# A change to a kernel

A Trainium2 kernel in raw Bass. Each change is traced through the code before it is run; then its result is given, and at the end why.

## The inputs

The reference program's inputs, by name, type and shape:

~~~text
x: float32 [8, 128, 512]
ctx_4096: float32 [8, 128, 512]
mask_BxSxS2_bk0: bool [8, 128, 128]
L0_attn_up_w: float32 [128, 512]
L0_attn_gate_w: float32 [128, 512]
L0_attn_local_point: float32 [128]
L0_attn_local_approx_output: float32 [512, 128]
L0_attn_fuse_weight: float32 [512, 128, 6]
L0_attn_discount_factor: float32 [6]
L0_attn_ffn_gate_w: float32 [1248, 512]
L0_attn_ffn_up_w: float32 [1248, 512]
L0_attn_ffn_down_w: float32 [512, 1248]
L0_xattn_position_bias: float32 [32, 128, 128]
L0_xattn_ln_weight: float32 [512]
L0_xattn_w_q: float32 [4096, 512]
L0_xattn_w_k: float32 [4096, 512]
L0_xattn_w_v: float32 [4096, 512]
L0_xattn_w_out: float32 [512, 4096]
L0_ffn_Wg: float32 [1376, 512]
L0_ffn_Wu: float32 [1376, 512]
L0_ffn_Wd: float32 [512, 1376]
L0_ffn_ag: float32 [1376]
L0_ffn_au: float32 [1376]
L0_ffn_ad: float32 [512]
~~~

## The kernel

This version passes the check below. Parts that the changes do not touch are left out, as marked.

~~~python
import itertools
from contextlib import ExitStack
import concourse.bass as bass
from concourse import mybir
P = 128
F32 = mybir.dt.float32
F32R = mybir.dt.float32r
BF16 = mybir.dt.bfloat16
U8 = mybir.dt.uint8
U32 = mybir.dt.uint32
I32 = mybir.dt.int32
ALU = mybir.AluOpType
ACT = mybir.ActivationFunctionType
AX_X = mybir.AxisListType.X
BATCH, SEQ, D = 8, 128, 512
HALVES = 2
HB = BATCH // HALVES
N = HB * SEQ
C = D // P
TT = N // P
HEADS = 32
GH = 4
# ... lines 23 to 33 left out
A30, T30 = HALVES * A1, HALVES * T1
POLY_STEPS = 3 + ORDERS
LAST_T = T30 + HALVES * F3 - 1
HN = HALVES * HEADS
PART_END = {0: T1 - 1, 1: T30 - 1, 5: T30 + F3 - 1, 6: LAST_T}
FEW = P // HB
LEAD_K, LEAD_T = 7, 6
RING = 2 * GH
# ... lines 42 to 49 stand in the diff
    return n % BLOCK + (0, 0, BLOCK, BLOCK)[n // BLOCK]
def shared(n):
    return n // BLOCK % 2 == 0
def shared_count(n):
    return min(n + 1, BLOCK) + min(max(n + 1 - 2 * BLOCK, 0), BLOCK)
def keys_in(n):
    return 3 if n < LEAD_K and n % 2 == 1 else 1
HALF_OF_PART = (0, 1, 0, 1, 0, 1, 0)
NORMALISED = (0, 1, 3, 4, 5)
ATTENDED = {2: BLOCK, 3: 3 * BLOCK, 4: HN}
# ... lines 60 to 71 left out
def decoder_kernel(nc, xT, ctxT, ctxF, x_tok, mask, consts, ad, a1, b1, ax, wqn, wvh, bx, bias, biasF, w3, out):
    with ExitStack() as ctx:
        def sb(name, shape, dt=F32):
            return ctx.enter_context(nc.sbuf_tensor(name, shape, dt))
        def two(name, shape, dt=F32):
            return [sb(f"{name}{i}", shape, dt) for i in range(2)]
        def sem(name):
            return ctx.enter_context(nc.semaphore(name))
        with ExitStack() as sharing:
            u_lo = [sharing.enter_context(nc.sbuf_tensor(f"u_lo{i}", [P, D], F32R)) for i in range(2)]
        a_raw, a_hi, a_lo = two("a_raw", [P, 2 * C * P]), two("a_hi", [P, 2, C, P], F32R), two("a_lo", [P, 2, C, P], F32R)
        b_raw, b_hi, b_lo = two("b_raw", [P, D]), two("b_hi", [P, D], F32R), two("b_lo", [P, D], F32R)
        with ExitStack() as early:
            def first(name, shape, dt=F32):
                return early.enter_context(nc.sbuf_tensor(name, shape, dt))
# ... lines 87 to 92 left out
        wq, wv = two("wq", [P, D]), two("wv", [P, D])
# ... lines 94 to 113 left out
        wv_hi, wv_lo = [t[:] for t in b_hi], [t[:] for t in b_lo]
# ... lines 115 to 121 left out
        prob_t = two("prob_t", [P, N])
# ... lines 123 to 126 left out
        with ExitStack() as sharing:
            p_hi = [sharing.enter_context(nc.sbuf_tensor(f"p_hi{i}", [P, P], F32R)) for i in range(2)]
# ... lines 129 to 138 left out
        resid = sb("resid", [P, HALVES * TT, D])
        normed = sb("normed", [P, TT, D])
# ... lines 141 to 153 left out
        bank = [ctx.enter_context(nc.psum_tensor(f"bank{i}", [P, 512], F32)) for i in range(4)]
        acc = [ctx.enter_context(nc.psum_tensor(f"acc{t}", [P, D], F32)) for t in range(TT)]
# ... lines 156 to 163 left out
        wk_hi_ok, wk_lo_ok, wv_hi_ok, wv_lo_ok = sem("wk_hi_ok"), sem("wk_lo_ok"), sem("wv_hi_ok"), sem("wv_lo_ok")
        kept_k_ok, kept_v_ok = sem("kept_k_ok"), sem("kept_v_ok")
# ... lines 166 to 170 left out
        feat_hi_ok, feat_lo_ok = sem("feat_hi_ok"), sem("feat_lo_ok")
# ... lines 172 to 174 left out
        score_mm, turned_mm, v_mm = sem("score_mm"), sem("turned_mm"), sem("v_mm")
        k_mm, t_mm, u_mm, out_used = sem("k_mm"), sem("t_mm"), sem("u_mm"), sem("out_used")
# ... lines 177 to 180 left out
        k_ok, t_ok, v_ok, u_ok = sem("k_ok"), sem("t_ok"), sem("v_ok"), sem("u_ok")
        added_ok, neg_max_ok, exp_ok = sem("added_ok"), sem("neg_max_ok"), sem("exp_ok")
        shifted_ok, sum_ok = sem("shifted_ok"), sem("sum_ok")
        inv_ok, prob_ok, turned_ok = sem("inv_ok"), sem("prob_ok"), sem("turned_ok")
# ... lines 185 to 188 left out
        wk_rest_ok, wv_rest_ok = sem("wk_rest_ok"), sem("wv_rest_ok")
        p_hi_ok, p_lo_ok, u_lo_ok = sem("p_hi_ok"), sem("p_lo_ok"), sem("u_lo_ok")
# ... lines 191 to 206 left out
        def _(sp):
# ... lines 208 to 224 left out
            def load_k(n):
                if n == WK_RING - 1:
                    sp.wait_ge(hidden_ok, HALVES * F1)
                if n >= WK_RING:
                    sp.wait_ge(k_mm, n - WK_RING + 1)
                sp.dma_start(wk[n % WK_RING][:], ax[head_of(n)][:, D:]).then_inc(wk_dma[n % WK_RING], 16)
            def load_v(n):
                if n >= 2:
                    sp.wait_ge(v_mm, n - 1)
                sp.dma_start(wv[n % 2][:], wvh[head_of(n)]).then_inc(wv_dma[n % 2], 16)
# ... lines 235 to 285 left out
            for n in range(-LEAD_K, HN):
                if n < 0:
                    load_k(n + LEAD_K + WK_RING)
                if 2 <= n + LEAD_T + 2 < HN:
                    load_q(n + LEAD_T + 2)
# ... lines 291 to 293 left out
                if 0 <= n and WK_RING <= n + LEAD_K + WK_RING < HN:
                    load_k(n + LEAD_K + WK_RING)
# ... lines 296 to 298 left out
                    load_v(n + 2)
                if n == 3 * BLOCK + 2:
                    sp.wait_ge(out_used, 3 * BLOCK)
# ... lines 302 to 308 stand in the diff
            for h in range(HALVES):
                a0, t0 = A30 + h * F3, T30 + h * F3
                def load_step3(f, static_f):
# ... lines 312 to 321 left out
            for t in range(TT - 1):
                sp.wait_ge(last_act_ok, t + 1)
                sp.dma_start(out[0, t], resid[:, t, :]).then_inc(last_out_dma, 16)
            sp.wait_ge(last_ok, 1)
            sp.dma_start(out[0, TT - 1][:P // 2], resid[:P // 2, TT - 1, :]).then_inc(last_out_dma, 16)
            sp.wait_ge(last_out_dma, (TT + 1) * 16)
        @block.gpsimd
        def _(pool):
# ... lines 330 to 365 left out
            def normalise(p):
# ... lines 367 to 373 left out
                if p < 2:
                    for t in range(TT):
                        pool.wait_ge(normed_ok, p * TT + t + 1)
                        pool.tensor_scalar(normed[:, t, :], resid[:, half * TT + t, :], rms_scale[:, t:t + 1], None,
# ... lines 378 to 381 left out
            for h in range(HALVES):
                pool.dma_start(resid[:, h * TT:(h + 1) * TT, :], x_tok[h]).then_inc(resid_dma, 16)
# ... lines 384 to 394 left out
            pool.wait_ge(top_ok, 1)
            pool.partition_all_reduce(piece_all[:, 1:2], piece_all[:, 0:1], P, bass.bass_isa.ReduceOp.max).then_inc(all_ok, 1)
# ... lines 397 to 411 stand in the diff
                x = resid[:, HALF_OF_PART[p] * TT + t, :]
                pool.tensor_tensor(x, normed[:, t, :], x, ALU.add).then_inc(acc_sum, 1)
# ... lines 414 to 417 left out
            for t in range(TT):
                pool.wait_ge(part_ok, t + 1)
                pool.dma_start(out[1, t], resid[:, TT + t, :]).then_inc(out_dma, 16)
# ... lines 421 to 427 left out
        def _(pe):
            def passes(out_ap, w_hi, w_lo, x_hi, x_lo, start, stop):
                products = [(w_hi, x_hi)] + [(w_hi, x_lo)] * (x_lo is not None) + [(w_lo, x_hi)] * (w_lo is not None)
                for k, (w, x) in enumerate(products):
                    mm = pe.matmul(out_ap, w, x, start=start and k == 0, stop=stop and k == len(products) - 1,
                                   skip_group_check=True)
                return mm
            def project(bank_, par, which, half, low=True, last=False):
                x_hi, x_lo = (last_hi, last_lo) if last else (feat_hi, feat_lo)
                for c in range(C):
                    mm = passes(bank_[:], a_hi[par][:, which, c, :], a_lo[par][:, which, c, :] if low else None,
                                x_hi[half][:, c, :], x_lo[half][:, c, :], c == 0, c == C - 1)
                return mm
            def down(m, par, part, first=False, last=False, low=True, tiles=range(TT)):
                pe.wait_ge(b_lo_ok, m + 1)
                pe.wait_ge(tile_lo_ok, m + 1)
                for t in tiles:
                    if first and part > 0:
                        pe.wait_ge(acc_read, (part - 1) * TT + t + 1)
                    rows = slice(t * P, (t + 1) * P)
                    mm = passes(acc[t][:], tile_hi[par][:, rows], tile_lo[par][:, rows], b_hi[par][:],
                                b_lo[par][:] if low else None,
                                first, last)
                    if last and t < TT - 1:
                        mm.then_inc(acc_full, 1)
                if tiles[-1] == TT - 1:
                    mm.then_inc(b_used, 1)
            def transposes(p, c, bank_, src):
                pe.wait_ge(operand_ok, (p + 1) * TT)
                for t in range(TT):
                    mm = pe.transpose(bank_[:, t * P:(t + 1) * P], src[:, t, c * P:(c + 1) * P], ident)
                mm.then_inc(feat_mm, 1)
            def gate(a, par, half, done, low=True, last=False):
                pe.wait_ge(a_lo_ok, a + 2)
                pe.wait_ge(silu_ok, done)
                project(bank[0], par, 0, half, low=low, last=last).then_inc(first_mm, 1)
            def up(par, half, done, low=True, last=False, into=bank[1]):
                pe.wait_ge(hidden_ok, done)
                project(into, par, 1, half, low=low, last=last).then_inc(a_used, 1)
            for h in range(HALVES):
# ... lines 468 to 472 left out
                if h == 0:
# ... lines 474 to 476 left out
                    for c in range(C):
# ... lines 478 to 491 left out
                        mm = pe.matmul(bank[0][:], a_hi[0][:, 0, c, :], feat_lo[0][:, c, :], start=False, stop=(c == C - 1),
                                       skip_group_check=True)
                    mm.then_inc(first_mm, 1)
# ... lines 495 to 527 left out
            down(T30 - 2, (T30 - 2) % 2, h)
            pe.wait_ge(xn_ok, 2)
            transposes(0, 3, bank[3], normed)
            def attention(few):
                def keys(n):
                    half, par, raw = half_of(n), n % 2, n % WK_RING
                    keys_bank = bank[keys_in(n)]
                    pe.wait_ge(wk_dma[raw], 16 * (n // WK_RING + 1))
                    if shared(n):
                        pe.wait_ge(few_lo_ok, 1)
                        if n < POOL_K:
                            pe.wait_ge(wk_lo_ok, n + 1)
                        else:
                            pe.wait_ge(wk_rest_ok, shared_count(n) - POOL_K)
                    if n == 0:
                        pe.wait_ge(hidden_ok, HALVES * F1)
                    elif n == 1:
                        pe.wait_ge(xn_ok, C)
                    else:
# ... lines 547 to 558 stand in the diff
                            mm = passes(keys_bank[:, 0:HALVES * P], wk_hi[par][:, chunk], wk_lo[par][:, chunk],
                                        few_hi[:, c, :], few_lo[:, c, :], c == 0, c == C - 1)
                        else:
# ... lines 562 to 568 stand in the diff
                    pe.wait_ge(wqi_dma[par], 16 * (n // 2 + 1))
                    if n == 0:
                        pe.wait_ge(silu_ok, HALVES * F1)
                    else:
                        pe.wait_ge(t_ok, n)
                    if n == BLOCK:
                        pe.wait_ge(xn_ok, HALVES * C)
                    if shared(n):
                        few_keys = k_ring[:, n % RING, half * P:(half + 1) * P]
# ... lines 578 to 591 stand in the diff
                            pe.wait_ge(few_bias_ok, 2)
                        for k, rows in enumerate((few_bias_hi, few_bias_lo)):
                            pe.matmul(bank[2][:].rearrange("p (b k) -> p b k", b=HB), ident_r[:],
# ... lines 595 to 602 left out
                def group_scores(g, part):
# ... lines 604 to 610 left out
                    for b in range(2 * part, 2 * part + 2):
                        for c in range(C):
                            mm = pe.matmul(bank[2][:, b * P:(b + 1) * P].rearrange("p (k h) -> p h k", h=GH),
                                           xn[half][:, c, b * SEQ:(b + 1) * SEQ], t_ring[g % 2][:, :, c, b, :], start=False, stop=(c == C - 1),
                                           skip_group_check=True)
                    if part == 1:
                        mm.then_inc(score_mm, GH)
                def head_scores(n):
# ... lines 619 to 623 left out
                    add_bias(n, g, j)
                    for b in range(HB):
                        mm = pe.matmul(bank[2][:, b * P:(b + 1) * P], t_ring[g % 2][:, j, b, :, :].rearrange("p b k -> p (b k)"),
# ... lines 627 to 636 stand in the diff
                    else:
                        for b in range(HB):
                            mm = pe.transpose(bank[3][:, b * P:(b + 1) * P], prob[n % 2][:, b, :], ident)
                    mm.then_inc(turned_mm, 1)
                def values(n):
                    half, par = half_of(n), n % 2
                    pe.wait_ge(wv_dma[par], 16 * (n // 2 + 1))
# ... lines 644 to 655 stand in the diff
                    elif shared(n):
                        pe.wait_ge(wv_rest_ok, shared_count(n) - POOL_V)
                    elif few:
                        pe.sem_inc(v_mm, 1)
                        return
                    if few:
                        for c in range(C):
                            chunk = slice(c * P, (c + 1) * P)
                            mm = passes(bank[3][:, 0:HALVES * P], wv_hi[par][:, chunk], wv_lo[par][:, chunk],
                                        few_hi[:, c, :], few_lo[:, c, :], c == 0, c == C - 1)
                    else:
                        for b in range(HB):
                            for c in range(C):
                                mm = pe.matmul(bank[3][:, b * P:(b + 1) * P], ctx_raw[half][:, c * N + b * SEQ:c * N + (b + 1) * SEQ],
                                               wv[par][:, c * P:(c + 1) * P], start=(c == 0), stop=(c == C - 1))
                    mm.then_inc(v_mm, 1)
# ... lines 672 to 677 stand in the diff
                        pe.wait_ge(wo_dma[slot], 16 * (n // WO_RING + 1))
                        if shared(n):
                            few_values = v_sb[par][:, half * P:(half + 1) * P]
                        else:
                            pe.wait_ge(kept_v_ok, shared_count(n - BLOCK))
                            few_values = kept_v[n % BLOCK]
                        mm = pe.matmul(bank[1][:], few_values, wo[slot][:], start=True, stop=True)
                    else:
                        pe.wait_ge(turned_ok, n + 1)
                        for b in range(HB):
                            mm = pe.matmul(bank[1][:, b * P:(b + 1) * P], v_sb[par][:, b * P:(b + 1) * P],
                                           prob_t[par][:, b * P:(b + 1) * P], start=True, stop=True)
                    mm.then_inc(u_mm, 1)
                def weigh(n):
                    part = {0: 2, BLOCK: 3, 3 * BLOCK: 4}.get(n)
                    par, slot, begins, ends = n % 2, n % WO_RING, part is not None, n + 1 in ATTENDED.values()
                    pe.wait_ge(turned_ok, n + 1)
                    pe.wait_ge(u_ok, n + 1)
                    if shared(n):
                        pe.wait_ge(u_lo_ok, shared_count(n))
                        pe.wait_ge(p_hi_ok, shared_count(n))
                        pe.wait_ge(p_lo_ok, shared_count(n))
                    if not few:
                        pe.wait_ge(wo_dma[slot], 16 * (n // WO_RING + 1))
                    if few and shared(n):
                        for k, (weights, values_) in enumerate(((p_hi, u_hi), (p_hi, u_lo), (p_lo, u_hi))):
                            for b in range(HB):
                                if begins and k == 0:
                                    pe.wait_ge(acc_read, (part - 1) * TT + b + 1)
                                rows = slice(b * FEW, (b + 1) * FEW)
                                mm = pe.matmul(acc[b][:], weights[par][rows, :], values_[par][rows, :], start=begins and k == 0,
                                               stop=ends and k == 2, skip_group_check=True)
                                if ends and k == 2 and b < HB - 1:
                                    mm.then_inc(acc_full, 1)
                        mm.then_inc(out_used, 1)
                        return
                    for b in range(HB):
                        if begins:
                            pe.wait_ge(acc_read, (part - 1) * TT + b + 1)
                        if few:
                            rows = slice(b * FEW, (b + 1) * FEW)
                            mm = pe.matmul(acc[b][:], prob_t[par][rows, 0:P], u_sb[par][rows, :], start=begins, stop=ends,
                                           skip_group_check=True)
                        elif shared(n):
                            columns = slice(b * P, (b + 1) * P)
                            pe.matmul(acc[b][:], u_hi[par][:, columns].bitcast(F32), wo[slot][:], start=begins, stop=False,
                                      skip_group_check=True)
                            mm = pe.matmul(acc[b][:], u_lo[par][:, columns].bitcast(F32), wo[slot][:], start=False, stop=ends,
                                           skip_group_check=True)
                        else:
                            mm = pe.matmul(acc[b][:], u_sb[par][:, b * P:(b + 1) * P], wo[slot][:], start=begins, stop=ends,
                                           skip_group_check=True)
                        if ends and b < HB - 1:
# ... lines 731 to 737 stand in the diff
                    else:
                        pe.wait_ge(feat_lo_ok, (p - 2) * C + c)
# ... lines 740 to 745 stand in the diff
                        group_scores(0, n + 2)
                    if 0 <= n + LEAD_T < HN:
                        if n == FEATURES_1 + 1:
# ... lines 749 to 792 stand in the diff
                        gate(A30, A30 % 2, 0, HALVES * F1, last=True)
                    if few and n == UP_30:
                        pe.wait_ge(added_ok, HN)
# ... lines 796 to 803 stand in the diff
                    pe.wait_ge(added_ok, HN)
                    up(A30 % 2, 0, HALVES * F1, last=True, into=bank[2])
                pe.wait_ge(u_ok, HN)
                weigh(HN - 1)
# ... lines 808 to 814 left out
            def last_block(low):
                def step3(f, sf, h, first=False):
                    a, t, done = f + (A30 + h * F3), f + (T30 + h * F3 - 1), f + (HALVES * F1 + h * F3)
                    gate(a, (A30 + h * F3 + sf) % 2, h, done, low=low, last=True)
                    up((A30 + h * F3 + sf) % 2, h, done, low=low, last=True)
                    down(t, (T30 + h * F3 - 1 + sf) % 2, 5 + h, first=first, low=low)
                s0 = HALVES * F1
                gate(A30 + 1, (A30 + 1) % 2, 0, s0 + 1, low=low, last=True)
# ... lines 823 to 837 left out
                pe.wait_ge(feat_lo_ok, C + 1)
                transposes(3, 2, bank[2], x1)
                pe.wait_ge(feat_lo_ok, C + 2)
# ... lines 841 to 843 left out
                pe.wait_ge(feat_lo_ok, 2 * C)
# ... lines 845 to 862 left out
        def _(act):
# ... lines 864 to 866 left out
            def split_a(n, par):
# ... lines 868 to 870 left out
                act.activation(a_hi[par][:].rearrange("p w c k -> p (w c k)"), a_raw[par][:], ACT.Copy).then_inc(a_hi_ok, 1)
            def split_b(m, par):
# ... lines 873 to 875 left out
                act.activation(b_hi[par][:], b_raw[par][:], ACT.Copy).then_inc(b_hi_ok, 1)
# ... lines 877 to 899 left out
            def chunk(p, c, bank_):
                act.wait_ge(feat_mm, p * C + c + 1)
                if p < 2:
                    act.activation(xn[p][:, c, :], bank_[:], ACT.Copy,
                                   scale=const[:, COL_LNW + c:COL_LNW + c + 1]).then_inc(xn_ok, 1)
                else:
                    act.activation(last_hi[p - 2][:, c, :], bank_[:], ACT.Copy).then_inc(feat_hi_ok, 1)
# ... lines 907 to 910 left out
            def split_k(n):
                act.wait_ge(wk_dma[n % WK_RING], 16 * (n // WK_RING + 1))
                if n >= 2:
                    act.wait_ge(k_mm, n - 1)
                act.activation(wk_hi[n % 2], wk[n % WK_RING][:], ACT.Copy).then_inc(wk_hi_ok, 1)
            def split_v(n):
                act.wait_ge(wv_dma[n % 2], 16 * (n // 2 + 1))
                if n >= 2:
                    act.wait_ge(v_mm, n - 1)
                else:
                    act.wait_ge(b_used, T30)
                act.activation(wv_hi[n % 2], wv[n % 2][:], ACT.Copy).then_inc(wv_hi_ok, 1)
# ... lines 923 to 929 left out
            for c in range(C):
                act.wait_ge(chunk_dma[c], 16)
                if c == 1:
                    act.wait_ge(gate_dma, 16)
                    act.activation(a_hi[0][:, 0, 1:, :].rearrange("p c k -> p (c k)"), a_raw[0][:, P:C * P],
                                   ACT.Copy).then_inc(a_hi_ok, 1)
                act.activation(feat_hi[0][:, c, :], stage[:, c * N:(c + 1) * N], ACT.Copy).then_inc(stage_hi_ok, 1)
            act.wait_ge(a_dma[0], 16)
            act.activation(a_hi[0][:, 1].rearrange("p c k -> p (c k)"), a_raw[0][:, C * P:], ACT.Copy).then_inc(a_hi_ok, 1)
# ... lines 939 to 941 left out
            for h in range(HALVES):
# ... lines 943 to 946 left out
                if h == 0:
                    act.wait_ge(ident_set, 2)
                    act.activation(ident_r[:], ident_raw, ACT.Copy).then_inc(ident_ok, 1)
# ... lines 950 to 984 left out
            act.wait_ge(b_lo_ok, T30)
            def copy_keys(n):
                act.wait_ge(k_mm, n + 1)
                if shared(n):
                    other = 1 - half_of(n)
                    if n >= BLOCK:
                        act.wait_ge(t_mm, n - BLOCK + 1)
                    act.activation(kept_k[n % BLOCK], bank[keys_in(n)][:, other * P:(other + 1) * P], ACT.Copy).then_inc(kept_k_ok, 1)
                if n >= RING:
                    act.wait_ge(score_mm, n - RING + 1)
                act.activation(k_ring[:, n % RING, :], bank[keys_in(n)][:], ACT.Copy).then_inc(k_ok, 1)
            def copy_queries(n):
                act.wait_ge(t_mm, n + 1)
                if n >= RING:
                    act.wait_ge(score_mm, n - RING + 1)
                act.activation(t_ring[n // GH % 2][:, n % GH].rearrange("p c b k -> p (c b k)"), bank[0][:], ACT.Copy).then_inc(t_ok, 1)
            def copy_turned(n):
# ... lines 1002 to 1010 stand in the diff
                    act.wait_ge(turned_mm, n - 1)
                act.activation(prob[n % 2][:], score[n % GH][:], ACT.Exp).then_inc(exp_ok, 1)
            def copy_values(n):
                act.wait_ge(v_mm, n + 1)
                if shared(n):
                    other = 1 - half_of(n)
                    if n >= BLOCK:
                        act.wait_ge(u_mm, n - BLOCK + 1)
                    act.activation(kept_v[n % BLOCK], bank[3][:, other * P:(other + 1) * P], ACT.Copy).then_inc(kept_v_ok, 1)
                if n >= 2:
                    act.wait_ge(u_mm, n - 1)
                act.activation(v_sb[n % 2][:], bank[3][:], ACT.Copy).then_inc(v_ok, 1)
            def copy_outer(n):
                act.wait_ge(u_mm, n + 1)
                if n >= 2:
# ... lines 1026 to 1076 stand in the diff
                feed(f + (A30 + h * F3), (A30 + h * F3 + sf) % 2, f + (T30 + h * F3), (T30 + h * F3 + sf) % 2,
                     f + (s0 + h * F3), last_block=True, f=f, split_next=split_next)
            split_b(T30, T30 % 2)
            copy_turned(HN - 1)
            copy_outer(HN - 1)
            act.wait_ge(hidden_ok, s0 + 1)
            tile_from(T30, T30 % 2, hidden[T30 % 2])
# ... lines 1084 to 1090 left out
            a, m, f = A30 + F3 - 1, T30 + F3 - 1, F3 - 1
            chunk(3, 0, bank[2])
            chunk(3, 1, bank[3])
# ... lines 1094 to 1113 left out
            act.dma_start(out[0, TT - 1][P // 2:], resid[P // 2:, TT - 1, :]).then_inc(last_out_dma, 16)
        @block.vector
        def _(dve):
# ... lines 1117 to 1145 left out
            def rest_k(n):
                dve.wait_ge(wk_hi_ok, shared_count(n))
                low(wk_lo[n % 2], wk[n % WK_RING][:], wk_hi[n % 2].bitcast(F32)).then_inc(wk_lo_ok, 1)
            def rest_v(n):
                dve.wait_ge(wv_hi_ok, shared_count(n))
# ... lines 1151 to 1157 stand in the diff
                low(u_lo[n % 2][:], bank[1][:], u_hi[n % 2][:].bitcast(F32)).then_inc(u_lo_ok, 1)
            def few_bias_rests():
                for part in range(2):
# ... lines 1161 to 1183 left out
            def chunk(p, c, bank_):
                dve.wait_ge(feat_hi_ok, (p - 2) * C + c + 1)
                low(last_lo[p - 2][:, c, :], bank_[:], last_hi[p - 2][:, c, :].bitcast(F32)).then_inc(feat_lo_ok, 1)
# ... lines 1187 to 1192 left out
            def residual(p):
                for t in range(TT):
# ... lines 1195 to 1207 left out
                    else:
                        dve.tensor_tensor(normed[:, t, :], acc[t][:], ad_sb[:], ALU.mult).then_inc(acc_read, 1)
# ... lines 1210 to 1216 left out
            def variances(p):
# ... lines 1218 to 1224 left out
                dve.sem_inc(moments_ok, 1)
# ... lines 1226 to 1243 left out
            for h in range(HALVES):
# ... lines 1245 to 1299 left out
                if h == 0:
# ... lines 1301 to 1306 left out
                    for j in range(GH):
                        dve.tensor_scalar(mask_add[j][:], mask_u8, key_scale[:, 0:1], MASKED, ALU.mult, ALU.subtract).then_inc(key_scale_ok, 1)
# ... lines 1309 to 1315 left out
            dve.wait_ge(tile_lo_ok, T30 - 1)
# ... lines 1317 to 1321 left out
            dve.wait_ge(tile_lo_ok, T30)
# ... lines 1323 to 1345 left out
            dve.wait_ge(tile_lo_ok, T30)
            dve.wait_ge(piece_free, SCANS)
            dve.tensor_reduce(piece_all[:, 0:1], piece_top[:], AX_X, ALU.max).then_inc(top_ok, 1)
# ... lines 1349 to 1371 stand in the diff
                    if m % GH == 0:
                        add_mask(m + 1)
                    if m % GH == 1:
                        add_mask(m + 1)
# ... lines 1376 to 1384 stand in the diff
                    variances(1)
                if n == BLOCK + 1:
                    residual(2)
                if n == 3 * BLOCK + 1:
                    residual(3)
                if n == 3 * BLOCK + 2:
                    variances(2)
            s0 = HALVES * F1
            def step3(f, sf, h, split_next=True, after=None):
                feed(f + (A30 + h * F3), (A30 + h * F3 + sf) % 2, f + (T30 + h * F3), (T30 + h * F3 + sf) % 2,
                     f + (s0 + h * F3), last_block=True, f=f, split_next=split_next, after=after)
            split_a(A30 + 1, (A30 + 1) % 2)
            product(A30, s0, T30, T30 % 2, True, 0, second=bank[2])
            split_b(T30, T30 % 2)
            dve.wait_ge(hidden_ok, s0 + 1)
            tile_rest(T30, T30 % 2, hidden[T30 % 2])
# ... lines 1401 to 1424 left out
            last = TT - 1
            for t in range(TT):
# ... lines 1427 to 1430 left out
                dve.tensor_tensor(normed[:, t, :], acc[t][:], ad_sb[:], ALU.mult).then_inc(acc_read, 1)
            x = resid[:, last, :]
            dve.wait_ge(acc_read, 7 * TT)
            dve.tensor_tensor(x, normed[:, last, :], x, ALU.add).then_inc(last_sum, 1)
            def measured(t):
# ... lines 1436 to 1439 left out
                dve.bn_stats(stats[:, t, :], resid[:, t, :]).then_inc(last_stats, 1)
# ... lines 1441 to 1451 left out
            dve.tensor_scalar(x, x, moments[:, last, 0:1], scale[:, last:TT], ALU.subtract, ALU.mult).then_inc(last_ok, 1)
# ... lines 1453 to 1506 left out
~~~

## The check

Each version is built for the chip and then run in the instruction-level simulator with its race detector on. The run must end, and the outputs must be finite and agree with the reference within bounds. A version can fail by a data race, a semaphore race, a deadlock, NaN or inf, wrong values, a read of memory that it has not written, or a refusal by the build. The simulator fills memory that was never written with NaN and refuses most reads of bytes that still belong to an earlier tile.

## Change 1, to the kernel above

~~~diff
--- before.py
+++ after.py
@@ -42,8 +42,9 @@
 BLOCK = HEADS // 2
 WO_RING, WK_RING = 4, 3
 POOL_K, POOL_V = LEAD_K + 2, 2
-FEATURES_1, FEATURES_2 = BLOCK - LEAD_T - 2, HN - LEAD_T
-GATE_30, UP_30 = HN - 3, HN - 2
+FEATURES_1 = BLOCK - LEAD_T - 2
+FEATURES_2 = {HN - 10: 0, HN - 7: 1, HN - 6: 2, HN - 5: 3}
+LOAD_30, GATE_30, UP_30 = HN - 6, HN - 4, HN - 3
 def half_of(n):
     return (0, 1, 1, 0)[n // BLOCK]
 def head_of(n):
@@ -302,7 +303,7 @@
                     load_a(A30, A30 % 2, w3[0][:, 0:2 * D])
                 if n % GH == 1 and 2 <= n // GH + 2 < HALVES * GROUPS:
                     load_bias(n // GH + 2)
-                if n == FEATURES_2:
+                if n == LOAD_30:
                     sp.wait_ge(t_mm, HN)
                     load_a(A30 + 1, (A30 + 1) % 2, w3[1][:, 0:2 * D])
                     load_b(T30, T30 % 2, w3[0][:, 2 * D:])
@@ -397,15 +398,15 @@
             pool.wait_ge(all_ok, 1)
             pool.tensor_copy(low_flag[:], piece_all[:, 1:2]).then_inc(flag_ok, 1)
             for n in range(POOL_V - 1, HN):
-                if n + 1 < HN and shared(n + 1):
-                    pool.wait_ge(wv_hi_ok, shared_count(n + 1))
-                    pool.tensor_tensor(wv_lo[(n + 1) % 2], wv[(n + 1) % 2][:], wv_hi[(n + 1) % 2].bitcast(F32),
-                                       ALU.subtract).then_inc(wv_rest_ok, 1)
                 k = n + LEAD_K + 1
                 if k < HN and shared(k):
                     pool.wait_ge(wk_hi_ok, shared_count(k))
                     pool.tensor_tensor(wk_lo[k % 2], wk[k % WK_RING][:], wk_hi[k % 2].bitcast(F32),
                                        ALU.subtract).then_inc(wk_rest_ok, 1)
+                if n + 1 < HN and shared(n + 1):
+                    pool.wait_ge(wv_hi_ok, shared_count(n + 1))
+                    pool.tensor_tensor(wv_lo[(n + 1) % 2], wv[(n + 1) % 2][:], wv_hi[(n + 1) % 2].bitcast(F32),
+                                       ALU.subtract).then_inc(wv_rest_ok, 1)
             normalise(2)
             def add_scaled(p, t):
                 pool.wait_ge(acc_read, p * TT + t + 1)
@@ -547,12 +548,12 @@
                         copied = n if n >= LEAD_K else n - 1
                         pe.wait_ge(k_ok, copied)
                         pe.wait_ge(kept_k_ok, shared_count(copied - 1))
+                    if few and not shared(n):
+                        pe.sem_inc(k_mm, 1)
+                        return
                     if n > LEAD_K + 1:
                         pe.wait_ge(u_ok, n - LEAD_K - 1)
                         pe.wait_ge(u_lo_ok, shared_count(n - LEAD_K - 2))
-                    if few and not shared(n):
-                        pe.sem_inc(k_mm, 1)
-                        return
                     for c in range(C):
                         chunk = slice(c * P, (c + 1) * P)
                         if few:
@@ -562,7 +563,7 @@
                             mm = pe.matmul(keys_bank[:], wk[raw][:, chunk], ctx_raw[half][:, c * N:(c + 1) * N],
                                            start=(c == 0), stop=(c == C - 1))
                     mm.then_inc(k_mm, 1)
-                def queries(n):
+                def queries(n, chunks=range(C)):
                     half, par = half_of(n), n % 2
                     pe.wait_ge(k_ok, n + 1)
                     pe.wait_ge(wq_dma[par], 16 * (n // 2 + 1))
@@ -578,14 +579,15 @@
                     else:
                         pe.wait_ge(kept_k_ok, shared_count(n - BLOCK))
                         few_keys = kept_k[n % BLOCK]
-                    for c in range(C):
+                    for c in chunks:
                         if few:
                             mm = pe.matmul(bank[0][:, c * P:(c + 1) * P], wq[par][:, c * P:(c + 1) * P], few_keys,
                                            start=True, stop=True)
                         else:
                             mm = pe.matmul(bank[0][:], wqi[par][:, c * P:(c + 1) * P], xn[half][:, c, :],
                                            start=(c == 0), stop=(c == C - 1))
-                    mm.then_inc(t_mm, 1)
+                    if chunks[-1] == C - 1:
+                        mm.then_inc(t_mm, 1)
                 def add_bias(n, g, j):
                     if few:
                         if g == 0:
@@ -627,10 +629,9 @@
                                        k_ring[:, n % RING, b * SEQ:(b + 1) * SEQ], start=False, stop=True, skip_group_check=True)
                     mm.then_inc(score_mm, 1)
                 def turn(n):
-                    made = n + 1 if n + 1 < HN and shared(n + 1) else n
                     pe.wait_ge(prob_ok, n + 1)
-                    pe.wait_ge(v_ok, made + 1)
-                    pe.wait_ge(kept_v_ok, shared_count(made))
+                    pe.wait_ge(v_ok, n + 1)
+                    pe.wait_ge(kept_v_ok, shared_count(n))
                     if few:
                         j = n % GH
                         mm = pe.transpose(bank[3][:, 0:P], prob[n % 2][:].rearrange("p b k -> p (b k)")[:, j:N:GH], ident)
@@ -644,12 +645,7 @@
                     if n == 0:
                         pe.wait_ge(k_ok, LEAD_K)
                         pe.wait_ge(kept_k_ok, LEAD_K)
-                    elif shared(n):
-                        pe.wait_ge(v_ok, n)
-                        pe.wait_ge(kept_v_ok, shared_count(n - 1))
-                        if n > 1:
-                            pe.wait_ge(turned_ok, n - 1)
-                    elif not few:
+                    elif shared(n) or not few:
                         pe.wait_ge(turned_ok, n)
                     if shared(n) and n < POOL_V:
                         pe.wait_ge(wv_lo_ok, n + 1)
@@ -672,6 +668,9 @@
                 def outer(n):
                     half, par, slot = half_of(n), n % 2, n % WO_RING
                     pe.wait_ge(v_ok, n + 1)
+                    if n >= 1:
+                        pe.wait_ge(u_ok, n)
+                        pe.wait_ge(u_lo_ok, shared_count(n - 1))
                     pe.wait_ge(k_ok, min(n + LEAD_K + 2, HN))
                     pe.wait_ge(kept_k_ok, shared_count(min(n + LEAD_K + 1, HN - 1)))
                     if few:
@@ -731,7 +730,7 @@
                             mm.then_inc(acc_full, 1)
                     mm.then_inc(out_used, 1)
                 def features(p, c, src, done):
-                    if c % 2 == 0:
+                    if c % 2 == 0 or p == 2:
                         pe.wait_ge(t_ok, done)
                     if p < 2:
                         pe.wait_ge(xn_ok, p * C + c)
@@ -740,6 +739,8 @@
                     transposes(p, c, bank[0], src)
                 for n in range(-LEAD_K, HN + 1):
                     g, j = n // GH, n % GH
+                    making = 0 <= n < HN and shared(n)
+                    late = 0 <= n < HN and not shared(n)
                     if n < 0:
                         keys(n + LEAD_K)
                     if few and -2 <= n < 0:
@@ -749,44 +750,43 @@
                             pe.wait_ge(xn_ok, C + 2)
                         if n == FEATURES_1 + 2:
                             pe.wait_ge(xn_ok, 2 * C)
-                        queries(n + LEAD_T)
-                    late = 0 <= n < HN and not shared(n)
-                    if late and n + LEAD_K < HN:
-                        keys(n + LEAD_K)
-                    if n == HN:
-                        weigh(n - 2)
-                    if n == FEATURES_2 + 1:
-                        features(2, 3, resid[:, TT:2 * TT, :], HN)
-                    if 0 <= n < HN and not late:
-                        values(n)
-                        if n >= 2:
-                            weigh(n - 2)
-                    if n >= 1:
-                        turn(n - 1)
-                    if few and late:
-                        values(n)
-                    if late:
-                        weigh(n - 2)
+                        if n - 1 in FEATURES_2:
+                            pe.wait_ge(feat_lo_ok, FEATURES_2[n - 1] + 1)
+                        queries(n + LEAD_T, range(C // 2) if few and making else range(C))
+                    if n == -LEAD_K:
+                        down(T30 - 1, (T30 - 1) % 2, 1, last=True)
                     if not few and 0 <= n < HN and j < 2:
                         for m in range(n + 1, n + 2 + j):
                             head_scores(m)
-                    if n == FEATURES_1 or n == FEATURES_1 + 1:
-                        features(1, 2 * (n - FEATURES_1), normed, n + LEAD_T + 1)
-                    if n == FEATURES_2:
-                        features(2, 0, resid[:, TT:2 * TT, :], HN)
-                    if n >= 0 and not late and n + LEAD_K < HN:
+                    if making:
                         keys(n + LEAD_K)
-                    if n == -LEAD_K:
-                        down(T30 - 1, (T30 - 1) % 2, 1, last=True)
-                    if not few and late:
+                        if n >= 2:
+                            weigh(n - 2)
+                        if few:
+                            queries(n + LEAD_T, range(C // 2, C))
+                        if n >= 1:
+                            turn(n - 1)
+                            outer(n - 1)
+                        if n == FEATURES_1 or n == FEATURES_1 + 1:
+                            features(1, 2 * (n - FEATURES_1), normed, n + LEAD_T + 1)
                         values(n)
+                        if n == FEATURES_1 or n == FEATURES_1 + 1:
+                            features(1, 2 * (n - FEATURES_1) + 1, normed, n + LEAD_T + 1)
                     if late:
+                        if n + LEAD_K < HN:
+                            keys(n + LEAD_K)
+                        turn(n - 1)
+                        if few:
+                            values(n)
+                        weigh(n - 2)
+                        if n in FEATURES_2:
+                            features(2, FEATURES_2[n], resid[:, TT:2 * TT, :], min(n + LEAD_T + 1, HN))
+                        if not few:
+                            values(n)
                         outer(n - 1)
-                    if n == FEATURES_1 or n == FEATURES_1 + 1:
-                        features(1, 2 * (n - FEATURES_1) + 1, normed, n + LEAD_T + 1)
-                    if n == FEATURES_2:
-                        features(2, 1, resid[:, TT:2 * TT, :], HN)
-                    if n >= 1 and not late:
+                    if n == HN:
+                        weigh(n - 2)
+                        turn(n - 1)
                         outer(n - 1)
                     if n == GATE_30:
                         pe.wait_ge(feat_lo_ok, C)
@@ -796,8 +796,6 @@
                         up(A30 % 2, 0, HALVES * F1, last=True, into=bank[2])
                     if few and 1 <= j <= 2 and 0 <= g and g + 1 < HALVES * GROUPS:
                         group_scores(g + 1, j - 1)
-                    if n == FEATURES_2:
-                        features(2, 2, resid[:, TT:2 * TT, :], HN)
                     if not few and j == 3 and -1 <= n < HN - 1:
                         head_scores(n + 1)
                 if not few:
@@ -1002,9 +1000,10 @@
                 act.wait_ge(turned_mm, n + 1)
                 if n >= 2:
                     act.wait_ge(out_used, n - 1)
+                act.activation(prob_t[n % 2][:], bank[3][:], ACT.Copy).then_inc(turned_ok, 1)
                 if shared(n):
-                    act.activation(p_hi[n % 2][:], bank[3][:, 0:P], ACT.Copy).then_inc(p_hi_ok, 1)
-                act.activation(prob_t[n % 2][:], bank[3][:], ACT.Copy).then_inc(turned_ok, 1)
+                    act.wait_ge(turned_ok, n + 1)
+                    act.activation(p_hi[n % 2][:], prob_t[n % 2][:, 0:P], ACT.Copy).then_inc(p_hi_ok, 1)
             def exponentials(n):
                 act.wait_ge(shifted_ok, n + 1)
                 if n >= 2:
@@ -1026,51 +1025,58 @@
                     act.wait_ge(out_used, n - 1)
                 act.activation(u_hi[n % 2][:] if shared(n) else u_sb[n % 2][:], bank[1][:], ACT.Copy).then_inc(u_ok, 1)
             for n in range(-LEAD_K, HN):
-                late = n >= 0 and not shared(n)
-                if n < 0 or late and n + LEAD_K < HN and not shared(n + LEAD_K):
+                making, late = n >= 0 and shared(n), n >= 0 and not shared(n)
+                if n < 0:
                     copy_keys(n + LEAD_K)
-                if 0 <= n + LEAD_T < HN:
+                    if n + LEAD_T >= 0:
+                        copy_queries(n + LEAD_T)
+                    split_k(n + LEAD_K + 2)
+                    if n == -1:
+                        split_v(0)
+                        exponentials(0)
+                if making:
+                    k = n + LEAD_K + 1
+                    if n > 0 and shared(k):
+                        split_k(k)
+                    copy_keys(n + LEAD_K)
+                    exponentials(n + 1)
                     copy_queries(n + LEAD_T)
-                if n < 0:
-                    split_k(n + LEAD_K + 2)
-                if late and n + LEAD_K < HN and shared(n + LEAD_K):
-                    copy_keys(n + LEAD_K)
-                if n == FEATURES_2 + 1:
-                    chunk(2, 3, bank[0])
-                if n >= 0 and not late:
+                    if n >= 1:
+                        copy_turned(n - 1)
+                        copy_outer(n - 1)
+                    if n == FEATURES_1 or n == FEATURES_1 + 1:
+                        chunk(1, 2 * (n - FEATURES_1), bank[0])
+                    if shared(n + 1):
+                        split_v(n + 1)
                     copy_values(n)
-                if n >= 1:
+                    if n == FEATURES_1 or n == FEATURES_1 + 1:
+                        chunk(1, 2 * (n - FEATURES_1) + 1, bank[0])
+                if late:
+                    k = n + LEAD_K
+                    if k < HN and not shared(k):
+                        copy_keys(k)
+                    if n + LEAD_T < HN:
+                        copy_queries(n + LEAD_T)
+                    if k < HN and shared(k):
+                        copy_keys(k)
                     copy_turned(n - 1)
-                if n >= -1 and n + 1 < HN and shared(n + 1):
-                    split_v(n + 1)
-                if n > 0 and n + LEAD_K + 1 < HN and shared(n + LEAD_K + 1):
-                    split_k(n + LEAD_K + 1)
-                if n == FEATURES_1 or n == FEATURES_1 + 1:
-                    chunk(1, 2 * (n - FEATURES_1), bank[0])
-                if n == FEATURES_2:
-                    chunk(2, 0, bank[0])
-                if n >= 0 and not late and n + LEAD_K < HN:
-                    copy_keys(n + LEAD_K)
-                if late:
+                    if k + 1 < HN and shared(k + 1):
+                        split_k(k + 1)
                     copy_values(n)
+                    if n in FEATURES_2:
+                        chunk(2, FEATURES_2[n], bank[0])
                     copy_outer(n - 1)
-                if n == FEATURES_1 or n == FEATURES_1 + 1:
-                    chunk(1, 2 * (n - FEATURES_1) + 1, bank[0])
-                if n == FEATURES_2:
-                    chunk(2, 1, bank[0])
-                if n >= 1 and not late:
-                    copy_outer(n - 1)
-                if 0 <= n + 1 < HN:
-                    exponentials(n + 1)
-                if n == FEATURES_2:
-                    chunk(2, 2, bank[0])
+                    if n + 1 < HN:
+                        exponentials(n + 1)
+                    if n + 1 < HN and shared(n + 1):
+                        split_v(n + 1)
                 if n == 3 * BLOCK + 4:
                     act.wait_ge(v_mm, 3 * BLOCK)
                     split_a(A30, A30 % 2)
                 if n == GATE_30:
                     act.wait_ge(score_mm, HN)
                     split_a(A30 + 1, (A30 + 1) % 2)
-                if n == UP_30:
+                if n == HN - 2:
                     silu(A30, HALVES * F1, True, 0)
             s0 = HALVES * F1
             def step3(f, sf, h, split_next=True):
@@ -1151,7 +1157,6 @@
                 low(wv_lo[n % 2], wv[n % 2][:], wv_hi[n % 2].bitcast(F32)).then_inc(wv_lo_ok, 1)
             def rest_p(n):
                 dve.wait_ge(p_hi_ok, shared_count(n))
-                dve.wait_ge(turned_ok, n + 1)
                 low(p_lo[n % 2][:], prob_t[n % 2][:, 0:P], p_hi[n % 2][:].bitcast(F32)).then_inc(p_lo_ok, 1)
             def rest_u(n):
                 dve.wait_ge(u_ok, n + 1)
@@ -1349,23 +1354,20 @@
             dve.wait_ge(mask_ok, GH + 1)
             for n in range(-LEAD_K, HN):
                 m = n + 1
-                if n >= 2 and shared(n - 2):
-                    rest_u(n - 2)
                 if 0 <= m < HN and m % GH > 0:
                     find_max(m)
-                if n == FEATURES_2:
-                    chunk(2, 0, bank[0])
-                if n == FEATURES_2 + 1:
-                    chunk(2, 3, bank[0])
                 if n >= 0:
                     divide(n)
                 if 0 <= m < HN and m % GH == 0:
                     add_mask(m)
                     find_max(m)
+                if n in FEATURES_2:
+                    chunk(2, FEATURES_2[n], bank[0])
                 if n < 0:
                     rest_k(n + LEAD_K + 2)
                 if n >= 1 and shared(n - 1):
                     rest_p(n - 1)
+                    rest_u(n - 1)
                 if 0 <= m < POOL_V:
                     rest_v(m)
                 if 0 <= m < HN:
@@ -1376,9 +1378,6 @@
                         add_mask(m + 2)
                 if n == 3 * BLOCK + 4:
                     split_a(A30, A30 % 2)
-                if n == FEATURES_2:
-                    chunk(2, 1, bank[0])
-                    chunk(2, 2, bank[0])
                 if n == 1 - LEAD_K:
                     residual(1)
                 if n == 2 - LEAD_K:
~~~

### Trace

1. Hunks in order.
 - Constants: BLOCK=16, HN=64. FEATURES_1 stays 8; FEATURES_2 becomes {54:0, 57:1, 58:2, 59:3}; LOAD_30=58, GATE_30=60, UP_30=61.
 - SP: the load of A30+1 is keyed to LOAD_30, still 58.
 - Pool: the `wk_lo` subtraction goes before the `wv_lo` one.
 - `keys`: the few, unshared early return moves above the `u_ok`/`u_lo_ok` waits (bank 1).
 - `queries`: gains chunk ranges (bank 0, `t_mm`).
 - `turn`, `values`: waits on `v_ok`, `kept_v_ok` and `turned_ok` change (bank 3).
 - `outer`: gains `u_ok` and `u_lo_ok` waits (bank 1).
 - `features`: waits `t_ok` on every chunk for p=2.
 - PE loop: reordered into `making` and `late` arms.
 - ACT `copy_turned`: `p_hi` is made from `prob_t`, not bank 3. ACT loop reordered.
 - DVE: `rest_p` loses a wait, `rest_u` runs one iteration earlier, the feature chunks move.

2. Pool: can the swap block? At n=1, k=9 needs `split_k(9)`, which ACT issues first in iteration 1. `wv_lo` of 2 needs `split_v(2)`, later in the same ACT iteration. At n=24, k=32 needs `split_k(32)` from late iteration 24. At n=31, k=39 and then value 32 need `split_k(39)` and then `split_v(32)`, in that ACT order. This closes.

3. `queries` halves, few path. At n=0, `queries(6, range(2))` writes columns 0..255 of bank 0, and the second call writes the rest. Only the call with `chunks[-1] == C - 1` increments `t_mm`, so the count stays one per head. ACT's `copy_queries(6)` waits `t_mm` 7. The first half waits `t_ok` 6, so bank 0 is already drained. In the not-few path `range(C)` is passed once. This closes.

4. `p_hi`: ACT writes `prob_t[n % 2]`, waits `turned_ok` n+1, then reads it. `rest_p` waits `p_hi_ok`, which follows that wait, so the dropped `turned_ok` wait is implied. `prob_t` is rewritten two heads later behind `out_used` n+1, and `weigh(n)` had waited `p_lo_ok`. This closes.

5. Bank 3 in a making iteration: `turn(n-1)` waits `v_ok` n, so `copy_values(n-1)` is done. `values(n)` waits `turned_ok` n, so `copy_turned(n-1)` is done. The bank is ordered. The price is that `values(n)` now depends on this iteration's `copy_turned(n-1)`; the old shared arm needed only `turned_ok` n-1.

6. Bank 1 in a making iteration: `keys(n+7)` waits `u_ok` n-1 and `u_lo_ok` through head n-2. `outer(n-1)` waits `k_ok` n+8, so `copy_keys(n+7)` is done. For shared keys all writers and readers are ordered.

7. Does the early return lose something? On the few path at n=10, `keys(17)` is unshared: it increments `k_mm` without `u_lo_ok`. ACT's `copy_keys(17)` still reads bank 1, for `copy_keys` has no few arm. DVE's `rest_u(8)` also reads bank 1. ACT gets there after `copy_outer(8)` and `copy_values(9)`. None of the printed waits on that way depends on `rest_u(8)`: `values(9)` waits `turned_ok` and `wv_rest_ok`, and `copy_keys(17)` waits `k_mm` 18 and `score_mm` 10. PE writes stay ordered, since `outer(9)` waits `k_ok` 18. So two reads by different engines on one bank are unordered. The Trainium skill's PSUM page says a ScalarE read and a VectorE read of one bank and quadrant collide when simultaneous. This is a possible fault on the few path, dependent on timing and on whether the detector counts two reads.

8. DVE order: does `rest_u(n-1)` at iteration n block? It waits for `copy_outer(n-1)`, which in ACT's making arm follows `exponentials(n+1)`. DVE runs `find_max(n+1)` before `rest_u(n-1)`, also when (n+1)%4 is 0. So DVE itself does not close a ring here, provided the scores exist.

9. Do the scores exist when ACT needs them? ACT's making arm now runs `copy_keys(n + LEAD_K)`, `exponentials(n + 1)`, `copy_queries`, and then `copy_turned(n - 1)`. In the old loop `exponentials(n + 1)` came near the end, after `copy_turned` and `copy_outer`. Few path at n=3: head 4 is in group 1, whose scores come from `group_scores(1, 0)` at n=1 and `group_scores(1, 1)` at n=2. `exponentials(4)` can proceed.

10. Not-few path, j=0 and j=1: `head_scores(n+1)` and, at j=1, `head_scores(n+2)` were moved ahead of the making arm. At n=0, head 1 is scored first; at n=1, heads 2 and 3. So `exponentials(1)`, `(2)` and `(3)` are fed before `values` blocks. This closes for those heads.

11. Not-few path, j=3, n=3: head 4 is scored only by `if not few and j == 3 and -1 <= n < HN - 1: head_scores(n + 1)`, left at the end of the PE iteration. Before it PE runs `turn(2)`, `outer(2)` and `values(3)`. `values(3)` waits `turned_ok` 3. The increments are one per `copy_turned`: head 0 in ACT iteration 1, head 1 in iteration 2, head 2 in iteration 3. The third stands after `exponentials(4)`, which does `act.wait_ge(shifted_ok, n + 1)`, that is 5.

12. Can `shifted_ok` reach 5 otherwise? The body that increments it is left out, but head 4's shifted scores need head 4's scores, and DVE reaches `add_mask(4)` and `find_max(4)` in its iteration 3. Their source is `head_scores(4)`, behind `values(3)` on PE's queue. The ring is: PE `values(3)` waits for ACT `copy_turned(2)`; ACT is held at `exponentials(4)`; that waits on scores PE has not issued. The old code escaped because its `values(3)` asked for `turned_ok` 2 and ACT ran `copy_turned(2)` before `exponentials(4)`.

13. The tail: `features(2, 0)` at n=54 waits `t_ok` 61. `copy_queries(60)` is in ACT's late iteration 54, before `chunk(2, 0)`. The next `queries` waits `feat_lo_ok` 1. At n=57, `queries(63)` precedes the feature and `t_ok` 64 is met; 58 and 59 have no queries and wait `t_ok` 64. `transposes` for chunks 2 and 3 wait lines partly left out. `operand_ok` needs residual 2 only, at n=17. At n=60 `gate` waits `feat_lo_ok` C. This closes.

14. Ranking. The not-few ring is certain at n=3 on every schedule of that branch, early in the run. How the branch is chosen is in omitted lines, so whether the check takes it is not settled by the text. The few path shows no ring, only the unordered pair of reads in step 7. The forecast is that the kernel hangs where the full-key path runs; if only the few path is exercised, a pass is likelier than a reported bank conflict.

Verdict before the run: it deadlocks (chance of passing: 36 in 100).

### Result

The version failed with a data race.

~~~text
PsumBankConflict: PSUM bank conflict (core 0): Activation READ(bank1) and the earlier DVE READ(bank1) both use PSUM bank 1, partitions 0-31, and nothing orders them: the earlier instruction is DVE instruction #331 and engine Activation is only synchronized with DVE instructions through #326.
Prior Instruction I-14680 : DVE TensorTensor wait:S[u_ok]>=8 out=[dt.float32r@u_lo1_set:[[512, 128], [1, 512]]] in=[dt.float32@bank1_set:[[512, 128], [1, 512]], dt.float32@u_hi1_set:[[512, 128], [1, 512]]] op=AluOpType.subtract  update:S[u_lo_ok]++1
Current Instruction I-12464 : ACT Activation wait:S[score_mm]>=9 out=[dt.float32@k_ring_set:[[4096, 128], [1, 512]]] in=[dt.float32@bank1_set:[[512, 128], [1, 512]], 0, 1, 0] func=ActivationFunctionType.Copy  update:S[k_ok]++1
  Fil
~~~

## Trying a fix

Step 7 found this pair: the earlier DVE read, `u_ok` 8, is `rest_u(7)`; ACT's `score_mm` 9 is `copy_keys(16)`, released by the early return in `keys(16)`. The waits must precede that return. Steps 11 and 12 add a full-key ring, cured by scoring head `n + 1` earlier.

~~~diff
--- before.py
+++ after.py
@@ -549,10 +549,10 @@
                         pe.wait_ge(k_ok, copied)
                         pe.wait_ge(kept_k_ok, shared_count(copied - 1))
+                    if n > LEAD_K + 1:
+                        pe.wait_ge(u_ok, n - LEAD_K - 1)
+                        pe.wait_ge(u_lo_ok, shared_count(n - LEAD_K - 2))
                     if few and not shared(n):
                         pe.sem_inc(k_mm, 1)
                         return
-                    if n > LEAD_K + 1:
-                        pe.wait_ge(u_ok, n - LEAD_K - 1)
-                        pe.wait_ge(u_lo_ok, shared_count(n - LEAD_K - 2))
                     for c in range(C):
                         chunk = slice(c * P, (c + 1) * P)
@@ -759,4 +759,6 @@
                         for m in range(n + 1, n + 2 + j):
                             head_scores(m)
+                    if not few and j == 3 and -1 <= n < HN - 1:
+                        head_scores(n + 1)
                     if making:
                         keys(n + LEAD_K)
@@ -797,6 +799,4 @@
                     if few and 1 <= j <= 2 and 0 <= g and g + 1 < HALVES * GROUPS:
                         group_scores(g + 1, j - 1)
-                    if not few and j == 3 and -1 <= n < HN - 1:
-                        head_scores(n + 1)
                 if not few:
                     pe.wait_ge(added_ok, HN)
~~~

`keys(16)` now waits `u_lo_ok` 8, so `k_mm` 17 and ACT's read follow `rest_u(7)`; that count comes from the preceding iteration, so no new ring appears. On the full-key path head 4 is scored before `values(3)`, which frees `exponentials(4)`. The early scoring likely waits only for head 3's addition, already ahead on DVE. Left-out waits, or another bank conflict hidden after head 16, remain the main risk. Chance of passing: 77 in 100.

The patched version passed the check.

The pass confirms the restored order in `keys`. The patched version was not run on a chip. It cures the race and gives up the change's freedom to skip these waits for unshared heads; `u_ok` there is surplus, since ACT reads after its own copies. The moved `head_scores` had no separate run, so the ring and its cure are unproven. The forecast's "likely waits only for head 3's addition" guessed at left-out lines.

## Why change 1 failed

The deciding rule comes from the Trainium skill's PSUM page: any two different engines on one bank and quadrant at once collide, two reads included, and the colliding reads mostly get wrong data. In the earlier kernel the `u_lo_ok` wait stood above the return, and it also covered the unshared heads, whose keys PE skips but ACT still copies. A chip would be harmed whenever the two reads overlap; no chip run is shown.

The trace in hindsight. Step 7 found the mechanism one iteration after its first instance. The error is in step 14: "a pass is likelier than a reported bank conflict". It took a pair of reads as something a detector might ignore and a matter of timing. The page cited in step 7 lists ScalarE read with VectorE read among the pairings that collide, and the check reports a missing order, so the finding needed no lucky timing.

Step 13 also names the wrong part. `features(2, ...)` transposes `resid[:, TT:2 * TT, :]`, the second half, and by `HALF_OF_PART` and `ATTENDED` its attention ends with part 3, not part 2. DVE runs `residual(3)` at n=49 and `variances(2)` at n=50, so "residual 2 only, at n=17" does not fit. Both precede n=54, so this slip opens no ring; the increments of `operand_ok` are in omitted lines.

The ring of steps 11 and 12 was never run by itself, but its waits on PE and ACT are printed. PE would stop sooner than step 12 says: on that branch `outer(2)`, ahead of `values(3)`, already waits `turned_ok` 3, as it did in the old code, so the old code escaped by the order on ACT alone. That `shifted_ok` depends on those scores is likely, its lines being omitted. The ring belongs to the not-few branch, whereas the reported pair arises only on the few path. In the patched version `head_scores(4)` comes before both `outer(2)` and `values(3)`, so this ring is absent by the printed lines.

To carry over. When a change moves an early return above a semaphore wait, check whether another engine still touches the PSUM bank after the skipped work, and count two reads by ScalarE and VectorE of one bank and quadrant as a conflict when nothing orders them.
